# A change to a kernel

A Trainium2 kernel in raw Bass. Each change is traced through the code before it is run; then its result is given, and at the end why.

## The inputs

From the reference program:

~~~python
kernel_name = 'mk_cond_seq_d4_seqx_r8_04f84c'
~~~

The reference program's inputs, by name, type and shape:

~~~text
x: float32 [32, 128, 128]
itok_B_6_14: int32 [32]
condB_dt: float32 [32]
condB_gatescore: float32 [32]
condB_theta: float32 [32]
condB_phi: float32 [32]
L0_cond_ln_g: float32 [128]
L0_cond_ln_b: float32 [128]
L0_cond_subj_emb: float32 [32, 64]
L0_cond_hyp_w1: float32 [64, 128]
L0_cond_hyp_b1: float32 [128]
L0_cond_hyp_w2: float32 [128, 128]
L0_cond_hyp_b2: float32 [128]
L0_cond_sty_w1: float32 [128, 64]
L0_cond_sty_b1: float32 [64]
L0_cond_sty_w2: float32 [64, 256]
L0_cond_sty_b2: float32 [256]
L0_cond_router_w: float32 [128, 8]
L0_cond_exp_w1: float32 [8, 128, 512]
L0_cond_exp_b1: float32 [8, 512]
L0_cond_exp_w2: float32 [8, 512, 128]
L0_cond_exp_b2: float32 [8, 128]
L1_cond_A_grid: float32 [2, 128, 128]
L1_cond_B_grid: float32 [3, 128, 128]
L2_cond_Wq: float32 [128, 128]
L2_cond_bq: float32 [128]
L2_cond_Wk: float32 [128, 128]
L2_cond_bk: float32 [128]
L2_cond_Wv: float32 [128, 128]
L2_cond_bv: float32 [128]
L2_cond_Wo: float32 [128, 128]
L2_cond_bo: float32 [128]
L2_cond_W1: float32 [128, 512]
L2_cond_b1: float32 [512]
L2_cond_W2: float32 [512, 128]
L2_cond_b2: float32 [128]
L2_cond_gamma1: float32 [128]
L2_cond_beta1: float32 [128]
L2_cond_gamma2: float32 [128]
L2_cond_beta2: float32 [128]
~~~

## The kernel

This version passes the check below. Parts that the changes do not touch are left out, as marked.

~~~python
from contextlib import ExitStack
import numpy as np
import concourse.bass as bass
from concourse import mybir
F32 = mybir.dt.float32
F32R = mybir.dt.float32r
BF16 = mybir.dt.bfloat16
I32 = mybir.dt.int32
U32 = mybir.dt.uint32
ALU = mybir.AluOpType
ACT = mybir.ActivationFunctionType
AX = mybir.AxisListType
P = 128
B, T, D = 32, 128, 128
GB = 4
NG = B // GB
GT = GB * T
E, FF = 8, 512
FT = FF // P
NH, DH = 16, 8
RG = 4
HJ = NH // RG
NU = GB * RG
VW = DH + 1
LN_EPS, INORM_EPS = 1e-5, 1e-8
MASKED = -1.0e30
C_DT, C_GATE, C_COS, C_SIN, C_N = 0, 1, 2, 6, 10
TWO_PI_HI, TWO_PI_MID = 6.28125, 0.0019350051879882812
TWO_PI_LO = 2 * np.pi - 6.28125 - 0.0019350051879882812
ROUND = 12582912.0
def derivative_matrices(n):
    g, gg = np.zeros((n, n), np.float32), np.zeros((n, n), np.float32)
    for i in range(1, n - 1):
        g[i, i - 1], g[i, i + 1] = -0.5, 0.5
        gg[i, i - 1], gg[i, i], gg[i, i + 1] = 1, -2, 1
    g[0, :3], g[-1, -3:] = (-1.5, 2, -0.5), (0.5, -2, 1.5)
    gg[0, :4], gg[-1, -4:] = (2, -5, 4, -1), (-1, 4, -5, 2)
    return g, gg
R_B1 = 0
R_LNG, R_LNB, R_HB1, R_HB2, R_SB1, R_SB2 = (R_B1 + E * FT + i for i in range(6))
R_A = R_SB2 + 2
# ... lines 42 to 44 left out
R_N = R_FB1 + FT
N_ROW_LOADS, N_NET_LOADS, N_LATE_LOADS, N_SPREAD, N_ANGLES, N_CONDS = 8, 5, 21, 17, 16, 10
K_ID = 0
K_NEGID = K_ID + P
K_GX = K_NEGID + P
K_GXX = K_GX + P
K_MASK = K_GXX + P
K_MASKT = K_MASK + P
K_IOTA = K_MASKT + P
K_MQ, K_MK = K_IOTA + 1, K_IOTA + 2
K_E8 = K_IOTA + 3
K_GE = K_E8 + 8
K_AE = K_GE + 6
K_BE = K_AE + 8
K_N = K_BE + 8
ACT_HIGH = [*range(1, 12), *range(20, 28)]
POOL_LOW = [*range(4, 12)]
DVE_HIGH = [t for t in range(E * FT) if t not in ACT_HIGH]
DVE_LOW = [t for t in range(E * FT) if t not in POOL_LOW]
# ... lines 64 to 83 left out
    def __init__(self, sem, per):
        self.sem, self.per = sem, per
    def after(self, n, k=None):
        return n * self.per + (self.per if k is None else k)
def cond_seq_kernel(nc, a, out):
    with ExitStack() as ctx:
        def sb(name, shape, dt=F32):
            return ctx.enter_context(nc.sbuf_tensor(name, shape, dt))
        def sb_low(name, shape):
            with nc.sbuf_tensor(name, shape, F32) as full:
                pass
            return full, sb(name + "_low", shape, F32R)
        def bank(name):
            return ctx.enter_context(nc.psum_tensor(name, [P, 512], F32))
        def sem(name):
            return ctx.enter_context(nc.semaphore(name))
        def signal(name, per=1):
            return Signal(sem(name), per)
        def flat(t):
            return t[:].rearrange("p b d -> p (b d)")
# ... lines 104 to 118 left out
        def part(i, n=1):
            return raw[:, i * GT:(i + n) * GT]
        def part3(i):
            return part(i).rearrange("p (b d) -> p b d", b=GB)
# ... lines 123 to 127 left out
        cols = sb("cols", [P, R_N])
# ... lines 129 to 174 left out
        gate_rows = nc.dram_tensor("gate_rows", (2, E, GT), F32).ap()
# ... lines 176 to 201 left out
        halves, ones_v = sem("halves"), sem("ones_v")
        cols_ps, cols_done = sem("cols_ps"), sem("cols_done")
        hot_step, se_ps, se_done = sem("hot_step"), sem("se_ps"), sem("se_done")
        hyp1_ps, hyp1_done, hyp2_ps, hyp2_done = sem("hyp1_ps"), sem("hyp1_done"), sem("hyp2_ps"), sem("hyp2_done")
# ... lines 206 to 230 left out
        gated_done, y_added = signal("gated_done", E), signal("y_added", E - 1)
# ... lines 232 to 258 left out
        def await_(eng, sig, n, k=None):
            if isinstance(n, int) and n < 0:
                return
            eng.wait_ge(sig.sem, sig.after(n, k))
        def apart(eng):
            eng.memset(carrier[:], 0.0)
        def bc(ap, n):
            return ap.unsqueeze(1).broadcast_to([ap.shape[0], n, ap.shape[1]])
        def inner(ap, n):
            return ap.unsqueeze(2).broadcast_to([ap.shape[0], ap.shape[1], n])
        def col(r):
            return cols[:, r:r + 1]
        def free_hidden(eng, n, t):
            if t >= FT:
                await_(eng, exp_ps, n, t - FT + 1)
            else:
                await_(eng, exp_ps, n - 1, E * FT + t - FT + 1)
        def iterations(eng, emit):
            emit(0, 0, back=False, experts=True, pre=True)
            with eng.Fori(0, (NG - 2) // 2) as i:
                for u in range(2):
                    emit(i * 2 + 1 + u, (1 + u) % 2, back=True, experts=True, pre=True)
            emit(NG - 1, (NG - 1) % 2, back=True, experts=True, pre=False)
            emit(NG, NG % 2, back=True, experts=False, pre=False)
        A_Y, A_PDE, A_STATS1, A_NORM1, A_QK = 0, 5, 7, 9, 11
        A_STATS, A_NORM, A_AFFINE = 8, 11, 13
        A_STEPS, NK = 15, NU + 5
        K_INORM, K_ROUTER, K_GATES, K_GATES_T = 0, 10, 12, 18
        STEPS_AT = ((0, 1), (1, 2), (2, 3), (3, 9), (9, 14), (14, NK - 1), (NK - 1, NK))
        A_SPREAD, A_ANGLES = 9, 14
        A_CONTEXT, A_WO, A_STATS2, A_NORM2, A_FFN = 22, 23, 24, 26, 28
        PIECES = ((1,), (2, 3), (), ())
        def steps(at):
            return range(*STEPS_AT[at - A_STEPS]) if 0 <= at - A_STEPS < len(STEPS_AT) else range(0)
        def turned(k):
            b, r_ = divmod(k - (RG - 1 + 5), RG)
            return b if r_ == 0 and 0 <= b < GB else None
        def split(v, raw_, hi, lo, sem_, k):
            v.tensor_copy(hi, raw_).then_inc(sem_, 1)
            v.wait_ge(sem_, k + 1)
            v.tensor_tensor(lo, raw_, hi, ALU.subtract).then_inc(sem_, 1)
        def w1_of(e):
            return slice(e * FF, (e + 1) * FF)
        def split_w1_first(v, e):
            v.wait_ge(w1_in[e > 0], 16)
            split(v, w1[:, w1_of(e)], w1h[:, w1_of(e)], w1l[:, w1_of(e)], w1_split[0], 2 * e)
        def round_w1(act, e):
            act.wait_ge(w1_in[1], 16)
            act.activation(w1h[:, w1_of(e)], w1[:, w1_of(e)], ACT.Identity).then_inc(w1_high, 1)
        def split_w1(pool, e):
            pool.wait_ge(w1_high, e - 1)
            pool.tensor_tensor(w1l[:, w1_of(e)], w1[:, w1_of(e)], w1h[:, w1_of(e)], ALU.subtract).then_inc(w1_split[1], 1)
        def round_w2(act, e):
            act.wait_ge(w2_in[e > 0], 16)
            act.activation(w2h[:, e], w2[:, e], ACT.Identity).then_inc(w2_high, 1)
        def split_w2(pool, e):
            pool.wait_ge(w2_high, e + 1)
            pool.tensor_tensor(w2l[:, e], w2[:, e], w2h[:, e], ALU.subtract).then_inc(w2_split, 1)
        def split_rest(v, i):
            raw_, hi, lo = ((wqe, wqh, wql), (wke, wkh, wkl), (wv, wvh, wvl), (f1, f1h, f1l))[i]
            split(v, raw_[:], hi[:], lo[:], split_w[i // 2], 2 * (i % 2))
        def broadcast_gates(eng, n, p, e):
            if e == 0:
                await_(eng, comb_rowed, n)
            if e >= 2:
                await_(eng, gated_done, n, e - 1)
            else:
                await_(eng, gated_done, n - 1, E - 1 + e)
            eng.dma_start(comb_b[e % 2][:], gate_rows[p, e].partition_broadcast(P)).then_inc(comb_bc[e % 2].sem, 16)
        block = ctx.enter_context(nc.Block())
        @block.sync
        def _(sp):
            def load(dst, src, sem_):
                sp.dma_start(dst, src).then_inc(sem_, 16)
            def load_xa(n):
                first = first_batch(n)
                if not (isinstance(n, int) and n == 0):
                    await_(sp, ln0_xn, n - 1)
                load(xa[:], x_grp(first), xa_in.sem)
            def load_xb(n):
                first = first_batch(n)
                if not (isinstance(n, int) and n == 0):
                    await_(sp, f_done, n - 1)
                load(xb[:], x_grp(first), xb_in.sem)
            def first_batch(n):
                return n * GB if isinstance(n, int) else sp.snap(n * GB)
            def x_grp(first):
                return a["x"][bass.ds(first, GB), :, :].rearrange("b t d -> t b d")
            load_xa(0)
            load(ids_i[:], a["itok_B_6_14"].partition_broadcast(32), ids_in)
            load(subj, a["L0_cond_subj_emb"], ids_in)
            load(rows_a[R_B1:R_B1 + E * FT, :], a["L0_cond_exp_b1"].rearrange("e (t p) -> (e t) p", p=P), rows_in)
            for r, name in ((R_LNG, "L0_cond_ln_g"), (R_LNB, "L0_cond_ln_b")):
                load(rows_a[r:r + 1, :], a[name].unsqueeze(0), rows_in)
            for half in range(2):
                load(rows_a[R_SB1:R_SB1 + 1, 64 * half:64 * half + 64], a["L0_cond_sty_b1"].unsqueeze(0), rows_in)
            load_xa(1)
            r0 = R_A
            load(rows_b[R_B2 - r0:R_B2 - r0 + E, :], a["L0_cond_exp_b2"], late_in)
            for r, name in ((R_G1, "L2_cond_gamma1"), (R_BE1, "L2_cond_beta1"),
                            (R_G2, "L2_cond_gamma2"), (R_BE2, "L2_cond_beta2")):
                load(rows_b[r - r0:r - r0 + 1, :], a[name].unsqueeze(0), late_in)
            load(rows_b[R_FB1 - r0:R_FB1 - r0 + FT, :], a["L2_cond_b1"].rearrange("(r p) -> r p", p=P), late_in)
            for dst, name in ((wq_raw, "L2_cond_Wq"), (wk_raw, "L2_cond_Wk"), (wv[:], "L2_cond_Wv"),
                              (wo[:], "L2_cond_Wo"), (f1[:], "L2_cond_W1")):
                load(dst, a[name], late_in)
            load(bq_row, a["L2_cond_bq"].unsqueeze(0), late_in)
            load(bk_row, a["L2_cond_bk"].unsqueeze(0), late_in)
            for i, name in enumerate(("condB_dt", "condB_gatescore", "condB_theta", "condB_phi")):
                load(cond_in[:, i, :], a[name].partition_broadcast(P), late_in)
            load(ag[:], a["L1_cond_A_grid"].rearrange("c x y -> x c y"), late_in)
            load(bg[:], a["L1_cond_B_grid"].rearrange("c x y -> x c y"), late_in)
            load(fb2_b[:], a["L2_cond_b2"].partition_broadcast(P), stored.sem)
            for dst, name in ((bv_b, "L2_cond_bv"), (bo_b, "L2_cond_bo")):
                load(dst[:], a[name].partition_broadcast(P), late_in)
            load(f2[:], a["L2_cond_W2"].rearrange("(t p) d -> p t d", p=P), f2_in)
            load_xb(0)
            def rows_of_gates(n, p):
                await_(sp, comb_ct, n)
                load(gate_rows[p], comb_t[:], comb_rowed.sem)
            def store(n):
                first = first_batch(n)
                await_(sp, rotated, n)
                sp.dma_start(out[bass.ds(first, GB), :, :].rearrange("b t d -> t b d"),
                             fin[:]).then_inc(stored.sem, 16)
            rows_of_gates(0, 0)
            def emit(g, p, back, experts, pre):
                if pre and not (isinstance(g, int) and g == 0):
                    load_xa(g + 1)
                for e in range(1, E):
                    if experts and e == 2:
                        await_(sp, comb_rowed, g)
                    if experts and e >= 2:
                        broadcast_gates(sp, g, p, e)
                    if e == 3 and back and experts:
                        load_xb(g)
                    if e == 4 and pre:
                        rows_of_gates(g + 1, 1 - p)
                if back:
                    store(g - 1)
            iterations(sp, emit)
            await_(sp, stored, NG)
        @block.scalar
        def _(act):
            act.dma_start(cst[:], a["cst"]).then_inc(cst_in, 16)
            for r, n_, name in ((R_HB1, 1, "L0_cond_hyp_b1"), (R_HB2, 1, "L0_cond_hyp_b2"), (R_SB2, 2, "L0_cond_sty_b2")):
                act.dma_start(rows_a[r:r + n_, :], a[name].rearrange("(r p) -> r p", p=P)).then_inc(rows_in, 16)
            act.dma_start(w1[:, 0:FF], a["L0_cond_exp_w1"][0]).then_inc(w1_in[0], 16)
            for dst, name in ((hw1, "hyp_w1"), (hw2, "hyp_w2"), (sw1, "sty_w1"), (sw2, "sty_w2"), (rw[:], "router_w")):
                act.dma_start(dst, a["L0_cond_" + name]).then_inc(net_in, 16)
            def load_w2(e0, e1):
                act.dma_start(w2[:, e0:e1].rearrange("p e (t d) -> p e t d", d=D),
                              a["L0_cond_exp_w2"][e0:e1].rearrange("e (t p) d -> p e t d", p=P)).then_inc(w2_in[e0 > 0], 16)
            def large_loads():
                act.wait_ge(net_in, 16 * N_NET_LOADS)
                load_w2(0, 1)
                act.dma_start(w1[:, FF:].rearrange("p (e f) -> p e f", f=FF),
                              a["L0_cond_exp_w1"][1:E].rearrange("e d f -> d e f")).then_inc(w1_in[1], 16)
                load_w2(1, E)
            def style_network():
                act.wait_ge(hyp1_ps, 1)
                act.activation(hyp1[:], ps_x[1][:, 0:B], ACT.Relu, bias=col(R_HB1)).then_inc(hyp1_done, 1)
                large_loads()
                act.wait_ge(hyp2_ps, 1)
                act.activation(hyp2[:], ps_c[:, 0:B], ACT.Identity, bias=col(R_HB2)).then_inc(hyp2_done, 1)
                act.wait_ge(sty1_ps, 1)
                act.activation(sty1[:], ps_hid[0][0:64, 0:B], ACT.Relu,
                               bias=cols[0:64, R_SB1:R_SB1 + 1]).then_inc(sty1_done, 1)
                act.wait_ge(style_ps, 2)
                act.activation(sp_a[:], ps_hid[1][:, 0:B], ACT.Identity, bias=col(R_SB2)).then_inc(style_done, 1)
                act.activation(style[:, 1, :], ps_exp[:, 0:B], ACT.Identity, bias=col(R_SB2 + 1)).then_inc(style_done, 1)
                act.wait_ge(soft_v, 1)
                act.activation(sp_c[:], sp_b[:], ACT.Exp).then_inc(soft_a, 1)
                act.wait_ge(soft_a, 1)
                act.activation(sp_b[:], sp_c[:], ACT.Ln, bias=1.0).then_inc(soft_a, 1)
            def prepare(at):
                if at == 1:
                    act.wait_ge(cols_ps, 2)
                    act.activation(cols[:, R_A:R_N], ps_s[:, 0:R_N - R_A], ACT.Identity).then_inc(cols_done, 1)
                if at % FT == FT - 1 and at // FT + 2 < E:
                    round_w2(act, at // FT + 2)
                    if at // FT + 3 < E:
                        round_w1(act, at // FT + 3)
                if at == 0:
                    gap_exponential(0)
                if at == 1:
                    round_w2(act, 1)
                    round_w1(act, 2)
                if at == 2:
                    gates_out(0)
                if at == 4:
                    broadcast_gates(act, 0, 0, 0)
                if at == 5:
                    act.activation(id16[:], ident, ACT.Identity).then_inc(masks, 1)
                    act.activation(mask16[:], cst[:, K_MASK:K_MASK + P], ACT.Identity).then_inc(masks, 1)
                    act.activation(maskT16[:], cst[:, K_MASKT:K_MASKT + P], ACT.Identity).then_inc(masks, 1)
                    act.activation(ones_r[:], ident, ACT.Identity, scale=0.0, bias=1.0).then_inc(masks, 1)
                if at == A_ANGLES:
                    act.wait_ge(angles, N_ANGLES)
                    act.activation(ang[:], ang_r[:], ACT.Sin).then_inc(sines, 1)
            def affine(n):
                await_(act, xn0_t, n)
                await_(act, in_coef, n - 1)
                await_(act, h32_done, n - 1)
                act.activation(h_aff[:], ps_pre[:], ACT.Identity, bias=col(R_LNB), scale=col(R_LNG)).then_inc(haff.sem, 1)
            def gap_exponential(n):
                await_(act, gap_done, n)
                act.activation(gexp[:], gap[:], ACT.Exp).then_inc(gap_exp.sem, 1)
            def gates_out(n):
                await_(act, comb_tp, n)
                await_(act, comb_rowed, n - 1)
                act.activation(comb_t[:], ps_pre[0:E, :], ACT.Identity).then_inc(comb_ct.sem, 1)
            def relu(n, e, j):
                await_(act, hid_ps, n, e * FT + j + 1)
                free_hidden(act, n, e * FT + j)
                if e * FT + j in ACT_HIGH:
                    act.activation(hid_h[:, j, :], ps_hid[j % 2][:], ACT.Relu, bias=col(R_B1 + e * FT + j))
                act.activation(hid[:, j, :], ps_hid[j % 2][:], ACT.Relu,
                               bias=col(R_B1 + e * FT + j)).then_inc(hid_done.sem, 1)
            def layernorm_affine(n, which):
                await_(act, xn_t[which], n)
                act.activation(hn[:], ps_c[:], ACT.Identity, bias=col(R_BE1 + 2 * which),
                               scale=col(R_G1 + 2 * which)).then_inc(hn_done[which].sem, 1)
            def qk_low(n, j, which):
                await_(act, qk_ps, n, 2 * j + which + 1)
                if j >= 1:
                    await_(act, qk_done, n, 2 * j - 1 + which)
                act.activation(lo_part[which][:], ps_x[which][:], ACT.Identity, bias=qk_mb[:, which, j:j + 1],
                               scale=cst[:, K_MQ + which:K_MQ + which + 1]).then_inc(qk_lo.sem, 1)
            def exponential(n, u):
                await_(act, x_ps, n, u + 1)
                if u >= 2:
                    await_(act, pv_done, n, u - 1)
                act.activation(flat(pt[u % 2]), ps_x[u % 2][:], ACT.Exp).then_inc(exp_done.sem, 1)
            def values_out(n, b):
                await_(act, pv_done, n, RG * (b + 1))
                if b >= 1:
                    await_(act, pv_turned, n, b)
                act.activation(pvt[:], ps_c[:], ACT.Identity).then_inc(pv_out.sem, 1)
            def context_out(n):
                await_(act, cx_t, n)
                act.activation(cxt[:], ps_c[:], ACT.Identity).then_inc(cxt_done.sem, 1)
            def gelu(n, j):
                await_(act, f1_ps, n, j + 1)
                act.activation(gl[:, j, :], ps_x[j % 2][:], ACT.Gelu, bias=col(R_FB1 + j)).then_inc(gelu_done.sem, 1)
            def emit(g, p, back, experts, pre):
                n, m = g - 1, g + 1
                for s in range(E):
                    for j in range(FT):
                        at = s * FT + j
                        if experts and at == 5:
                            broadcast_gates(act, g, p, 1)
                        if experts:
                            relu(g, s, j)
                        if isinstance(g, int) and g == 0:
                            prepare(at)
                        if back and at == A_NORM1:
                            layernorm_affine(n, 0)
                        if back and A_QK <= at < A_QK + HJ:
                            qk_low(n, at - A_QK, 0)
                            qk_low(n, at - A_QK, 1)
                        if pre and at == A_AFFINE:
                            affine(m)
                        for k in steps(at):
                            if back and turned(k + 1) is not None:
                                values_out(n, turned(k + 1))
                            if back and 2 <= k < NU + 2:
                                exponential(n, k - 2)
                            if pre and k == K_GATES:
                                gap_exponential(m)
                            if pre and k == K_GATES_T:
                                gates_out(m)
# ... lines 531 to 538 left out
            act.wait_ge(cols_ps, 1)
            act.activation(cols[:, 0:R_A], ps_s[:, 0:R_A], ACT.Identity).then_inc(cols_done, 1)
            act.wait_ge(cols_done, 1)
            affine(0)
            style_network()
# ... lines 544 to 546 left out
        def _(pool):
            G = nc.gpsimd
# ... lines 549 to 552 left out
            def rsqrt(n, ve, rs, mv, eps, s_mv, s_ve, s_rs, reader):
                await_(pool, s_mv, n)
                G.tensor_tensor(ve[:], mv[:, :, 1], eps[:], ALU.add).then_inc(s_ve.sem, 1)
                await_(pool, s_ve, n)
                if reader is not None:
                    await_(pool, reader, n - 1)
                G.tensor_tensor(rs[:], ve[:], neg_half[:], ALU.pow).then_inc(s_rs.sem, 1)
            def pre_root(n):
                rsqrt(n, ve0, rs0, mv0, ln_eps, ln0_mv, ln0_ve, ln0_rs, ln0_xn)
            def inorm_coefficients(n):
                rsqrt(n, vei, rsi, mvi, inorm_eps, in_mv, in_ve, in_rs, None)
                if isinstance(n, int) and n == 0:
                    pool.wait_ge(soft_v, 3)
                G.tensor_copy(sty_g[:], style[:, :, bass.ds(n * GB, GB)]).then_inc(in_styled.sem, 1)
# ... lines 567 to 576 left out
                def grid(ins):
                    nonlocal k
                    k += 1
                    ins.then_inc(grids, 1)
                    pool.wait_ge(grids, k)
# ... lines 582 to 592 left out
            def add_expert(n, p, e):
                await_(pool, gated_done, n, e + 1)
                if e >= 2:
                    await_(pool, y_added, n, e - 1)
                G.tensor_tensor(y_t[p][:], y_t[p][:], gated[e % 2][:], ALU.add).then_inc(y_added.sem, 1)
            def hidden_low(n, t):
                await_(pool, hid_done, n, t + 1)
                j = t % FT
                G.tensor_tensor(hid_l[:, j, :], hid[:, j, :], hid_h[:, j, :], ALU.subtract).then_inc(hid_low_g.sem, 1)
            def pde_products(n):
                await_(pool, f_done, n)
                for dst, grid_ in ((v_, bg[:, 0, :]), (bf, bg[:, 1, :])):
                    G.tensor_tensor(dst[:], f[:], bc(grid_, GB), ALU.mult).then_inc(pde_pool.sem, 1)
            def conditions(n):
                G.tensor_copy(cond_g[:], cond[:, bass.ds(n * GB, GB), :]).then_inc(cond_ready.sem, 1)
            def norm_root(n, which):
                rsqrt(n, ven, rsn, mvn, ln_eps, ln_mv[which], ln_ve[which], ln_rs[which], None)
            def minus_maximum(n, u):
                await_(pool, mx_done, n, u + 1)
                if u >= 2:
                    await_(pool, x_ps, n, u - 1)
                G.tensor_tensor(dg[u % 2][:], bc(negid, HJ), inner(mx[u % 2][:], T), ALU.mult).then_inc(dg_done.sem, 1)
            def input_and_bias(n):
                await_(pool, x1in_done, n)
                G.tensor_tensor(xbo[:], x1in[:], bc(bo_b[:], GB), ALU.add).then_inc(xbo_done.sem, 1)
            def blend_so_far(n):
                await_(pool, xa2_done, n)
                G.tensor_tensor(x2b[:], xa2[:], bc(fb2_b[:], GB), ALU.add).then_inc(x2b_step.sem, 1)
                await_(pool, x2b_step, n, 1)
                G.tensor_tensor(x2b[:], x2b[:], x1in[:], ALU.subtract).then_inc(x2b_step.sem, 1)
                await_(pool, x2b_step, n, 2)
                G.tensor_tensor(x2b[:], x2b[:], inner(cond_g[:, :, C_GATE], D), ALU.mult).then_inc(x2b_step.sem, 1)
                await_(pool, x2b_step, n, 3)
                G.tensor_tensor(x2b[:], x2b[:], x1in[:], ALU.add).then_inc(sofar_done.sem, 1)
# ... lines 627 to 630 left out
                def coef(c, m):
                    v = cond_g[:, :, c:c + 4 if m == 1 else c + 3:m]
                    return v.unsqueeze(2).broadcast_to([P, GB, D // 4, 4 // m])
# ... lines 634 to 640 left out
            def emit(g, p, back, experts, pre):
# ... lines 642 to 644 left out
                for s in range(E):
                    for j in range(FT):
# ... lines 647 to 649 left out
                        if experts and j == 3 and s >= 2:
                            add_expert(g, p, s - 1)
                        if isinstance(g, int) and g == 0 and j == 0:
                            if s + 1 < E:
                                split_w2(pool, s + 1)
# ... lines 655 to 684 left out
                if back and (pre or not experts):
                    rotate(n)
                if isinstance(g, int) and g == 0:
                    pool.wait_ge(conds, N_CONDS)
            pre_root(0)
# ... lines 690 to 696 left out
        def _(dve):
            V = nc.vector
            def one_hot():
                dve.wait_ge(cst_in, 16)
                dve.wait_ge(ids_in, 32)
                V.tensor_copy(ids_f[:], ids_i[:]).then_inc(hot_step, 1)
                dve.wait_ge(hot_step, 1)
                V.tensor_scalar(onehot[:], ids_f[:], cst[0:32, K_IOTA:K_IOTA + 1], None, ALU.is_equal).then_inc(hot_step, 1)
                dve.wait_ge(se_ps, 1)
                V.tensor_copy(se[:], ps_x[0][0:64, 0:B]).then_inc(se_done, 1)
            def softplus():
                dve.wait_ge(style_done, 2)
                V.scalar_tensor_tensor(sp_b[:], sp_a[:], -1.0, sp_a[:], ALU.mult, ALU.min).then_inc(soft_v, 1)
                dve.wait_ge(soft_a, 2)
                V.scalar_tensor_tensor(sp_c[:], sp_a[:], 0.0, sp_b[:], ALU.max, ALU.add).then_inc(soft_v, 1)
                dve.wait_ge(soft_v, 2)
                V.tensor_scalar(style[:, 0, :], sp_c[:], 1e-8, None, ALU.add).then_inc(soft_v, 1)
# ... lines 714 to 728 left out
            def bias_columns():
                dve.wait_ge(bias_ps, 1)
                V.tensor_copy(qk_b[:].rearrange("p w j -> p (w j)"), ps_s[:, 0:2 * HJ]).then_inc(bias_done, 1)
                dve.wait_ge(bias_done, 1)
                V.tensor_tensor(qk_mb[:], qk_b[:], inner(cst[:, K_MQ:K_MQ + 2], HJ), ALU.mult).then_inc(bias_done, 1)
            def rotation_angles():
                k = 0
                def step(ins):
                    nonlocal k
                    k += 1
                    ins.then_inc(angles, 1)
                    dve.wait_ge(angles, k)
# ... lines 741 to 751 left out
            def conditions():
                dve.wait_ge(sines, 1)
                for c, src in ((C_DT, cond_in[:, 0, :]), (C_GATE, cond_in[:, 1, :]), (C_COS, ang[:, 2, :]),
                               (C_COS + 1, ang[:, 2, :]), (C_COS + 2, ang[:, 3, :]), (C_COS + 3, ang[:, 3, :]),
                               (C_SIN, ang[:, 0, :]), (C_SIN + 2, ang[:, 1, :])):
                    V.tensor_copy(cond[:, :, c], src).then_inc(conds, 1)
                for c, src in ((C_SIN + 1, ang[:, 0, :]), (C_SIN + 3, ang[:, 1, :])):
                    V.tensor_scalar(cond[:, :, c], src, -1.0, None, ALU.mult).then_inc(conds, 1)
            def prepare(at):
                if at == A_SPREAD - 1:
                    spread_qk()
                if at == A_SPREAD + 4:
                    bias_columns()
                if at == A_ANGLES - 1:
                    rotation_angles()
                if at == A_ANGLES + 1:
                    conditions()
                if at in (A_SPREAD + 1, A_SPREAD + 2):
                    split_rest(dve, at - A_SPREAD - 1)
            def hidden_split(n, t):
                e, j = divmod(t, FT)
                if t in DVE_HIGH + DVE_LOW:
                    await_(dve, hid_done, n, t + 1)
                if t in DVE_HIGH:
                    V.tensor_copy(hid_h[:, j, :], hid[:, j, :]).then_inc(hid_high.sem, 1)
                    await_(dve, hid_high, n, DVE_HIGH.index(t) + 1)
                if t in DVE_LOW:
                    V.tensor_tensor(hid_l[:, j, :], hid[:, j, :], hid_h[:, j, :], ALU.subtract).then_inc(hid_low.sem, 1)
            def mean_var(n, src, st, mv, s_stats, s_mv):
                for b in range(GB):
                    V.bn_stats(st[:, b, :], src(b)).then_inc(s_stats.sem, 1)
                await_(dve, s_stats, n)
                apart(nc.vector)
                for b in range(GB):
                    V.bn_aggr(mv[:, b, :], st[:, b, :]).then_inc(s_mv.sem, 1)
            def normalize(dst, src, mv, rs):
                for b in range(GB):
                    ins = V.tensor_scalar(dst[:, b, :], src[:, b, :], mv[:, b, 0:1], rs[:, b:b + 1],
                                          ALU.subtract, ALU.mult)
                return ins
            def pre_stats(n):
                await_(dve, xa_in, n)
                await_(dve, ln0_ve, n - 1)
                mean_var(n, lambda b: xa[:, b, :], st0, mv0, ln0_stats, ln0_mv)
            def pre_normalize(n):
                await_(dve, ln0_rs, n)
                await_(dve, ln0_mv, n)
                await_(dve, xn0_t, n - 1)
                normalize(xn, xa, mv0, rs0).then_inc(ln0_xn.sem, 1)
            def inorm_stats(n):
                await_(dve, haff, n)
                mean_var(n, lambda b: h_aff[:, b * T:(b + 1) * T], sti, mvi, in_stats, in_mv)
            def inorm_apply(n):
                await_(dve, in_coef, n)
                await_(dve, logits, n - 1)
                for b in range(GB):
                    t = slice(b * T, (b + 1) * T)
                    ins = V.tensor_scalar(h32[:, t], h_aff[:, t], in_s[:, b:b + 1], in_t[:, b:b + 1], ALU.mult, ALU.add)
                ins.then_inc(h32_done.sem, 1)
            def h_high(n, p):
                await_(dve, h32_done, n)
                await_(dve, hid_ps, n - 2)
                V.tensor_copy(hh[p][:], h32[:]).then_inc(hh_done.sem, 1)
            def h_low(n, p):
                await_(dve, hh_done, n)
                V.tensor_tensor(hl[p][:], h32[:], hh[p][:], ALU.subtract).then_inc(h_split.sem, 1)
            def top_two(n):
                await_(dve, logits, n)
                V.tensor_copy(lg[:].rearrange("p b e -> p (b e)"), ps_pre[:, 0:GB * E]).then_inc(lg_copied.sem, 1)
                await_(dve, lg_copied, n)
                apart(nc.vector)
                for b in range(GB):
                    V.max(top[:, b, :], lg[:, b, :]).then_inc(topped.sem, 1)
                await_(dve, topped, n)
                V.tensor_tensor(gap[:], top[:, :, 1], top[:, :, 0], ALU.subtract).then_inc(gap_done.sem, 1)
                for b in range(GB):
                    ins = V.max_index(top_i[:, b, :], top[:, b, :], lg[:, b, :])
                ins.then_inc(topi_done.sem, 1)
            def gates_of_two(n):
                await_(dve, topi_done, n)
                V.tensor_copy(top_f[:], top_i[:, :, 0:2].rearrange("p b k -> p k b")).then_inc(gate_step.sem, 1)
                await_(dve, gap_exp, n)
                V.tensor_scalar(gsum[:], gexp[:], 1.0, None, ALU.add).then_inc(gate_step.sem, 1)
                await_(dve, gate_step, n, 2)
                V.reciprocal(gates[:, 0, :], gsum[:]).then_inc(gate_step.sem, 1)
                await_(dve, gate_step, n, 3)
                V.tensor_tensor(gates[:, 1, :], gates[:, 0, :], gexp[:], ALU.mult).then_inc(gate_step.sem, 1)
                for k in range(2):
                    V.tensor_tensor(pick[:, k], inner(top_f[:, k, :], E), bc(cst[:, K_E8:K_E8 + E], GB),
                                    ALU.is_equal).then_inc(gate_step.sem, 1)
                await_(dve, gate_step, n, 6)
                V.tensor_tensor(pick[:], pick[:], gates[:].unsqueeze(3).broadcast_to([P, 2, GB, E]),
                                ALU.mult).then_inc(gate_step.sem, 1)
                await_(dve, gate_step, n, 7)
                await_(dve, comb_tp, n - 1)
                V.tensor_tensor(comb[:], pick[:, 0], pick[:, 1], ALU.add).then_inc(comb_done.sem, 1)
            def gate(n, p, e):
                await_(dve, exp_ps, n, (e + 1) * FT)
                await_(dve, comb_bc[e % 2], n, 16 * (e // 2 + 1))
                if e >= 1:
                    dst = gated[e % 2]
                    if e >= 3:
                        await_(dve, y_added, n, e - 2)
                    else:
                        await_(dve, y_added, n - 1)
                else:
                    dst = y_t[p]
                V.scalar_tensor_tensor(dst[:], ps_exp[:], col(R_B2 + e), comb_b[e % 2][:],
                                       ALU.add, ALU.mult).then_inc(gated_done.sem, 1)
            def pde(n, piece):
                if piece == 0:
                    await_(dve, y_back, n)
                    await_(dve, xb_in, n)
                    V.tensor_tensor(flat(f), ps_c[:], flat(xb), ALU.add).then_inc(f_done.sem, 1)
                    await_(dve, f_done, n)
                if piece == 1:
                    V.tensor_tensor(rb[:], f[:], bc(g_b2[:], GB), ALU.mult).then_inc(pde_v.sem, 1)
                    V.tensor_tensor(ua[:], f[:], bc(ag[:, 0, :], GB), ALU.mult).then_inc(pde_v.sem, 1)
                    await_(dve, pde_v, n, 1)
                    V.tensor_tensor(u_[:, :, 1:D - 1], rb[:, :, 2:D], rb[:, :, 0:D - 2], ALU.subtract).then_inc(pde_v.sem, 1)
                if piece == 2:
                    V.tensor_tensor(eu[:], edges(rb, 3), cst[:, K_GE:K_GE + 6].rearrange("p (s k) -> p s k", s=2)
                                    .unsqueeze(1).broadcast_to([P, GB, 2, 3]), ALU.mult).then_inc(pde_v.sem, 1)
                    await_(dve, pde_v, n, 4)
                    V.tensor_reduce(u_[:, :, 0:D:D - 1], eu[:], AX.X, ALU.add).then_inc(pde_v.sem, 1)
                    await_(dve, pde_v, n, 5)
                    V.tensor_tensor(u_[:], u_[:], ua[:], ALU.subtract).then_inc(u_done.sem, 1)
                if piece == 3:
                    V.tensor_tensor(wp[:], f[:], bc(g_p[:], GB), ALU.mult).then_inc(pde_v.sem, 1)
                    V.tensor_tensor(wm[:], f[:], bc(g_m[:], GB), ALU.mult).then_inc(pde_v.sem, 1)
                if piece == 4:
                    await_(dve, pde_v, n, 7)
                    V.tensor_tensor(w_[:, :, 1:D - 1], wp[:, :, 2:D], wm[:, :, 0:D - 2], ALU.add).then_inc(pde_v.sem, 1)
                    V.tensor_tensor(ew[:], edges(f, 4), g_edge[:].unsqueeze(1).broadcast_to([P, GB, 2, 4]),
                                    ALU.mult).then_inc(pde_v.sem, 1)
                    await_(dve, pde_v, n, 9)
                    V.tensor_reduce(w_[:, :, 0:D:D - 1], ew[:], AX.X, ALU.add).then_inc(pde_v.sem, 1)
                    await_(dve, pde_pool, n)
                    V.tensor_tensor(w_[:, :, 1:D - 1], w_[:, :, 1:D - 1], bf[:, :, 1:D - 1], ALU.subtract).then_inc(pde_v.sem, 1)
                if piece == 5:
                    await_(dve, pde_v, n)
                    await_(dve, pde_ps, n)
                    V.tensor_tensor(flat(df), ps_s[:], flat(w_), ALU.add).then_inc(df_done.sem, 1)
                    await_(dve, df_done, n)
                    await_(dve, cond_ready, n)
                    for b in range(GB):
                        V.scalar_tensor_tensor(fn[:, b, :], df[:, b, :], cond_g[:, b, C_DT:C_DT + 1], f[:, b, :],
                                               ALU.mult, ALU.add).then_inc(fn_done.sem, 1)
                    await_(dve, fn_done, n)
                    V.tensor_scalar(x1in[:], fn[:], 0.0, None, ALU.max).then_inc(x1in_done.sem, 1)
            def edges(t, w):
                v = t[:]
                return bass.AP(v.tensor, v.offset, [list(v.ap[0]), list(v.ap[1]), [D - w, 2], [1, w]])
            def norm_stats(n, which):
                src = (x1in, xa2)[which]
                await_(dve, (x1in_done, xa2_done)[which], n)
                mean_var(n, lambda b: src[:, b, :], stn, mvn, ln_stats[which], ln_mv[which])
            def norm_apply(n, which):
                await_(dve, ln_rs[which], n)
                await_(dve, ln_mv[which], n)
                if which == 1:
                    await_(dve, xn_t[0], n)
                normalize(xn0, (x1in, xa2)[which], mvn, rsn).then_inc(ln_xn[which].sem, 1)
            def norm_split(n, which):
                await_(dve, hn_done[which], n)
                V.tensor_copy(hnh[:], hn[:]).then_inc(hnh_done[which].sem, 1)
                await_(dve, hnh_done[which], n)
                V.tensor_tensor(hnl[:], hn[:], hnh[:], ALU.subtract).then_inc(hn_split[which].sem, 1)
            def qk_out(n, j, which):
                await_(dve, qk_lo, n, 2 * j + which + 1)
                dst = (qs, ks)[which]
                V.scalar_tensor_tensor(dst[:, j].rearrange("p b t -> p (b t)"), ps_x[which][:], qk_b[:, which, j:j + 1],
                                       lo_part[which][:], ALU.add, ALU.subtract).then_inc(qk_done.sem, 1)
            def v_out(n):
                await_(dve, v_ps, n)
                V.tensor_tensor(vs[:, :, :, 0:DH], ps_c[:].rearrange("p (b h d) -> p b h d", b=GB, d=DH),
                                bv_b[:].rearrange("p (h d) -> p h d", d=DH).unsqueeze(1).broadcast_to([P, GB, NH, DH]),
                                ALU.add).then_inc(v_done.sem, 1)
            def maximum(n, u):
                await_(dve, s_ps, n, u + 1)
                if u >= 2:
                    await_(dve, dg_done, n, u - 1)
                V.tensor_reduce(mx[u % 2][:], ps_s[:].rearrange("p (j t) -> p j t", j=HJ), AX.X, ALU.max).then_inc(mx_done.sem, 1)
            def context(n, b):
                await_(dve, pv_turned, n, b + 1)
                c = ps_pre[:].rearrange("p (i j d) -> p i j d", i=RG, d=32)
                V.reciprocal(rden[:], c[:, :, :, DH]).then_inc(rden_done.sem, 1)
                await_(dve, rden_done, n, b + 1)
                V.tensor_tensor(cx[:, b, :].rearrange("p (j i d) -> p i j d", i=RG, d=DH), c[:, :, :, 0:DH],
                                rden[:].unsqueeze(3).broadcast_to([P, RG, HJ, DH]), ALU.mult).then_inc(cx_done.sem, 1)
            def residual_1(n):
                await_(dve, wo_ps, n)
                await_(dve, xbo_done, n)
                V.tensor_tensor(flat(xa2), ps_s[:], flat(xbo), ALU.add).then_inc(xa2_done.sem, 1)
            def blend(n):
                await_(dve, f2_ps, n)
                await_(dve, sofar_done, n)
                for b in range(GB):
                    V.scalar_tensor_tensor(res[:, b, :], ps_s[:, b * D:(b + 1) * D], cond_g[:, b, C_GATE:C_GATE + 1],
                                           x2b[:, b, :], ALU.mult, ALU.add).then_inc(res_done.sem, 1)
            def emit(g, p, back, experts, pre):
                n, m = g - 1, g + 1
                for s in range(E):
                    for j in range(FT):
                        at = s * FT + j
                        if experts and j == 2 and s >= 1:
                            gate(g, p, s - 1)
                        if experts and at >= 1:
                            hidden_split(g, at - 1)
                        if isinstance(g, int) and g == 0:
                            prepare(at)
                        if back and at == A_Y:
                            pde(n, 0)
                        if back and A_Y + 2 <= at < A_Y + 6:
                            pde(n, at - A_Y - 1)
                        if back and at == A_PDE + 1:
                            pde(n, 5)
                        if back and at == A_STATS1:
                            norm_stats(n, 0)
                        if back and at == A_NORM1 - 1:
                            norm_apply(n, 0)
                        if back and at == A_QK - 1:
                            norm_split(n, 0)
                        if back and at == A_QK:
                            v_out(n)
                        if back and A_QK <= at < A_QK + HJ:
                            qk_out(n, at - A_QK, 0)
                            qk_out(n, at - A_QK, 1)
                        if pre and at == A_STATS:
                            pre_stats(m)
                        if pre and at == A_NORM:
                            pre_normalize(m)
                        for k in steps(at):
                            if back and k < NU:
                                maximum(n, k)
                            if pre and k == K_INORM:
                                inorm_stats(m)
                            if pre and k == K_INORM + 4:
                                inorm_apply(m)
                            if pre and k == K_INORM + 5:
                                h_high(m, 1 - p)
                            if pre and k == K_INORM + 6:
                                h_low(m, 1 - p)
                            if back and turned(k) is not None:
                                context(n, turned(k))
                            if pre and k == K_ROUTER:
                                top_two(m)
                            if pre and k == K_GATES + 1:
                                gates_of_two(m)
                        if back and at == A_WO:
                            residual_1(n)
                        if back and at == A_STATS2:
                            norm_stats(n, 1)
                        if back and at == A_NORM2 - 1:
                            norm_apply(n, 1)
                        if back and at == A_FFN - 1:
                            norm_split(n, 1)
                if experts:
                    hidden_split(g, E * FT - 1)
                    gate(g, p, E - 1)
                if back:
                    blend(n)
            pre_stats(0)
            pre_normalize(0)
            one_hot()
            inorm_stats(0)
            split_w1_first(dve, 0)
            softplus()
            inorm_apply(0)
            h_high(0, 0)
            h_low(0, 0)
            top_two(0)
            split_w1_first(dve, 1)
            gates_of_two(0)
            iterations(dve, emit)
        @block.tensor
        def _(pe):
            def three(o, wh, wl, xh, xl, start=True, stop=True):
                pe.matmul(o, wh, xh, start=start, stop=False)
                pe.matmul(o, wh, xl, start=False, stop=False)
                return pe.matmul(o, wl, xh, start=False, stop=stop)
            def style_network():
                pe.wait_ge(hot_step, 2)
                pe.wait_ge(net_in, 16 * N_NET_LOADS)
                pe.matmul(ps_x[0][0:64, 0:B], subj, onehot[:], start=True, stop=True).then_inc(se_ps, 1)
                pe.wait_ge(se_done, 1)
                pe.matmul(ps_x[1][:, 0:B], hw1, se[:], start=True, stop=True).then_inc(hyp1_ps, 1)
                pe.wait_ge(hyp1_done, 1)
                pe.matmul(ps_c[:, 0:B], hw2, hyp1[:], start=True, stop=True).then_inc(hyp2_ps, 1)
                pe.wait_ge(hyp2_done, 1)
                pe.matmul(ps_hid[0][0:64, 0:B], sw1, hyp2[:], start=True, stop=True).then_inc(sty1_ps, 1)
                pe.wait_ge(sty1_done, 1)
                pe.matmul(ps_hid[1][:, 0:B], sw2[:, 0:D], sty1[:], start=True, stop=True).then_inc(style_ps, 1)
                pe.matmul(ps_exp[:, 0:B], sw2[:, D:2 * D], sty1[:], start=True, stop=True).then_inc(style_ps, 1)
                pe.wait_ge(style_done, 2)
            def prepare(at):
                if at == 0:
                    pe.wait_ge(late_in, 16 * N_LATE_LOADS)
                    pe.transpose(ps_s[:, 0:R_N - R_A], rows_b, ident[0:R_N - R_A, 0:R_N - R_A]).then_inc(cols_ps, 1)
                if at == 2:
                    gates_transpose(0, False)
                if at == A_SPREAD + 3:
                    pe.wait_ge(spread, N_SPREAD)
                    pe.wait_ge(cols_done, 2)
                    for which, row in enumerate((bqe, bke)):
                        for j in range(HJ):
                            mm = pe.matmul(ps_s[:, which * HJ + j:which * HJ + j + 1], row[:, j * P:(j + 1) * P],
                                           ones1[:, 0:1], start=True, stop=True)
                    mm.then_inc(bias_ps, 1)
                if at == E * FT - 1:
                    pe.wait_ge(masks, 4)
                    pe.wait_ge(split_w[0], 4)
                    pe.wait_ge(split_w[1], 4)
                    pe.wait_ge(f2_in, 16)
            def pre_transpose(n):
                await_(pe, ln0_xn, n)
                await_(pe, comb_ct, n - 1)
                for b in range(GB):
                    mm = pe.transpose(ps_pre[:, b * T:(b + 1) * T], xn[:, b, :], ident)
                mm.then_inc(xn0_t.sem, 1)
            def router(n, back):
                await_(pe, h32_done, n)
                await_(pe, haff, n)
                if back:
                    await_(pe, cx_done, n - 2, 1)
                for b in range(GB):
                    mm = pe.matmul(ps_pre[:, b * E:(b + 1) * E], h32[:, b * T:(b + 1) * T], rw[:],
                                   start=True, stop=True)
                mm.then_inc(logits.sem, 1)
            def gates_transpose(n, back):
                await_(pe, comb_done, n)
                await_(pe, lg_copied, n)
                if back:
                    await_(pe, cx_done, n - 2, 3)
                for b in range(GB):
                    mm = pe.transpose(ps_pre[0:E, b * T:(b + 1) * T], comb[:, b, :], ident)
                mm.then_inc(comb_tp.sem, 1)
            def hidden(n, p, e, j):
                if e == 0 and j == 0:
                    await_(pe, h_split, n)
                if isinstance(n, int) and n == 0 and j == 0:
                    if e < 2:
                        pe.wait_ge(w1_split[0], 2 * (e + 1))
                    else:
                        pe.wait_ge(w1_split[1], e - 1)
                evicted(pe, n, e, j - 2)
                w = slice(e * FF + j * P, e * FF + (j + 1) * P)
                three(ps_hid[j % 2][:], w1h[:, w], w1l[:, w], hh[p][:], hl[p][:]).then_inc(hid_ps.sem, 1)
            def evicted(eng, n, e, j):
                if j < 0:
                    e, j = e - 1, j + FT
                if e < 0:
                    n, e = n - 1, E - 1
                await_(eng, hid_done, n, e * FT + j + 1)
            def expert_out(n, e, j):
                if isinstance(n, int) and n == 0 and j == 0:
                    pe.wait_ge(w2_split, e + 1)
                if j == 0 and e >= 1:
                    await_(pe, gated_done, n, e)
                elif j == 0:
                    await_(pe, gated_done, n - 1)
                t = e * FT + j
                if t in DVE_LOW:
                    await_(pe, hid_low, n, DVE_LOW.index(t) + 1)
                else:
                    await_(pe, hid_low_g, n, POOL_LOW.index(t) + 1)
                w = slice(j * D, (j + 1) * D)
                three(ps_exp[:], w2h[:, e, w], w2l[:, e, w], hid_h[:, j, :], hid_l[:, j, :],
                      start=(j == 0), stop=(j == FT - 1)).then_inc(exp_ps.sem, 1)
            def y_transpose(n, p):
                await_(pe, y_added, n)
                for b in range(GB):
                    mm = pe.transpose(ps_c[:, b * D:(b + 1) * D], y_t[p][:, b * T:(b + 1) * T], ident)
                mm.then_inc(y_back.sem, 1)
            def pde_rows(n):
                await_(pe, u_done, n)
                await_(pe, pde_pool, n, 1)
                pe.matmul(ps_s[:], cst[:, K_GX:K_GX + P], flat(u_), start=True, stop=False)
                pe.matmul(ps_s[:], cst[:, K_GXX:K_GXX + P], flat(v_), start=False, stop=True).then_inc(pde_ps.sem, 1)
            def norm_transpose(n, which):
                await_(pe, ln_xn[which], n)
                await_(pe, (f_done, cxt_done)[which], n)
                for b in range(GB):
                    mm = pe.transpose(ps_c[:, b * T:(b + 1) * T], xn0[:, b, :], ident)
                mm.then_inc(xn_t[which].sem, 1)
            def project_v(n):
                await_(pe, hn_split[0], n)
                for b in range(GB):
                    t = slice(b * T, (b + 1) * T)
                    mm = three(ps_c[:, b * D:(b + 1) * D], hnh[:, t], hnl[:, t], wvh[:], wvl[:])
                mm.then_inc(v_ps.sem, 1)
            def project_qk(n, j):
                for which, (wh, wl) in enumerate(((wqh, wql), (wkh, wkl))):
                    if j >= 1:
                        await_(pe, qk_done, n, 2 * j - 1 + which)
                    w = slice(j * P, (j + 1) * P)
                    three(ps_x[which][:], wh[:, w], wl[:, w], hnh[:], hnl[:]).then_inc(qk_ps.sem, 1)
            def head_scores(o, lhs, rhs, b, i):
                r = slice(32 * i, 32 * i + 32)
                for j in range(HJ):
                    mm = pe.matmul(o[:, j * T:(j + 1) * T], lhs[r, j, b, :], rhs[r, j, b, :],
                                   start=False, stop=(j == HJ - 1), skip_group_check=True)
                return mm
            def scores(n, u):
                b, i = divmod(u, RG)
                if u == 0:
                    await_(pe, df_done, n)
                    await_(pe, qk_done, n)
                else:
                    await_(pe, mx_done, n, u)
                pe.matmul(ps_s[:], id16[:], bc(mask16[:], HJ), start=True, stop=False, skip_group_check=True)
                head_scores(ps_s, qs, ks, b, i).then_inc(s_ps.sem, 1)
            def scores_turned(n, u):
                b, i = divmod(u, RG)
                if u >= 2:
                    await_(pe, exp_done, n, u - 1)
                o = ps_x[u % 2]
                pe.matmul(o[:], id16[:], bc(maskT16[:], HJ), start=True, stop=False, skip_group_check=True)
                head_scores(o, ks, qs, b, i)
            def less_maximum(n, u):
                await_(pe, dg_done, n, u + 1)
                pe.matmul(ps_x[u % 2][:], ones_r[:], flat(dg[u % 2]), start=False, stop=True,
                          skip_group_check=True).then_inc(x_ps.sem, 1)
# ... lines 1175 to 1196 left out
            def context_transpose(n):
                await_(pe, cx_done, n)
                for b in range(GB):
                    mm = pe.transpose(ps_c[:, b * T:(b + 1) * T], cx[:, b, :], ident)
                mm.then_inc(cx_t.sem, 1)
            def project_out(n):
                await_(pe, cxt_done, n)
                await_(pe, mx_done, n)
                for b in range(GB):
                    mm = pe.matmul(ps_s[:, b * D:(b + 1) * D], cxt[:, b * T:(b + 1) * T], wo[:], start=True, stop=True)
                mm.then_inc(wo_ps.sem, 1)
# ... lines 1208 to 1216 left out
            def ffn_out(n):
                await_(pe, gelu_done, n)
                await_(pe, xa2_done, n)
                for b in range(GB):
                    for j in range(FT):
                        mm = pe.matmul(ps_s[:, b * D:(b + 1) * D], gl[:, j, b * T:(b + 1) * T], f2[:, j, :],
                                       start=(j == 0), stop=(j == FT - 1))
                mm.then_inc(f2_ps.sem, 1)
            def keep_clock():
                for _ in range(6):
                    pe.matmul(ps_hid[0][:], id16[:], bc(mask16[:], HJ), start=True, stop=True)
# ... lines 1228 to 1238 left out
            def emit(g, p, back, experts, pre):
                n, m = g - 1, g + 1
                for s in range(E):
                    for j in range(FT):
                        at = s * FT + j
                        if experts:
# ... lines 1245 to 1247 left out
                            if j == FT - 1 and s < E - 1:
                                expert_out(g, s, 0)
                        if isinstance(g, int) and g == 0:
                            prepare(at)
                        if back and at == A_Y:
# ... lines 1253 to 1292 left out
def kernel(**inputs):
# ... lines 1294 to 1297 left out
    for name, value in list(inputs.items()) + [("cst", shape_constants())]:
        v = np.ascontiguousarray(value)
        arrays["in_" + name] = v
        args[name] = nc.dram_tensor("in_" + name, v.shape, mybir.dt.from_np(v.dtype), kind="ExternalInput").ap()
    out = nc.dram_tensor("out", (B, T, D), F32, kind="ExternalOutput").ap()
# ... lines 1303 to 1306 left out
~~~

## The check

Each version is built for the chip and then run in the instruction-level simulator with its race detector on. The run must end, and the outputs must be finite and agree with the reference within bounds. A version can fail by a data race, a semaphore race, a deadlock, NaN or inf, wrong values, a read of memory that it has not written, or a refusal by the build. The simulator fills memory that was never written with NaN and refuses most reads of bytes that still belong to an earlier tile. The race detector takes semaphore waits and drains, with what follows from them, as order. Queue order serves between TensorE's matmuls and transposes, except in the row-tile case below; on another engine it does not order a compute instruction's write after an earlier compute instruction's read, whatever the distance. It also counts as data races, when nothing orders them, two engines on one PSUM bank and 32-partition quadrant, reads included; two matmuls from different row tiles of one tiling mode into one bank and quadrant; and two Pool instructions in which different Q7 cores both read or both write the same 16 partitions, the cores being counted from each operand's start partition. A wait on an engine's compute instruction covers its earlier compute instructions. Most reads of SBUF or PSUM bytes last written under another tensor's name are refused, padding included.

## Change 1, to the kernel above

~~~diff
--- before.py
+++ after.py
@@ -432,7 +432,7 @@
                 act.wait_ge(soft_a, 1)
                 act.activation(sp_b[:], sp_c[:], ACT.Ln, bias=1.0).then_inc(soft_a, 1)
             def prepare(at):
-                if at == 1:
+                if at == 4:
                     act.wait_ge(cols_ps, 2)
                     act.activation(cols[:, R_A:R_N], ps_s[:, 0:R_N - R_A], ACT.Identity).then_inc(cols_done, 1)
                 if at % FT == FT - 1 and at // FT + 2 < E:
@@ -1045,7 +1045,7 @@
                 pe.matmul(ps_exp[:, 0:B], sw2[:, D:2 * D], sty1[:], start=True, stop=True).then_inc(style_ps, 1)
                 pe.wait_ge(style_done, 2)
             def prepare(at):
-                if at == 0:
+                if at == 3:
                     pe.wait_ge(late_in, 16 * N_LATE_LOADS)
                     pe.transpose(ps_s[:, 0:R_N - R_A], rows_b, ident[0:R_N - R_A, 0:R_N - R_A]).then_inc(cols_ps, 1)
                 if at == 2:
~~~

### Trace

1. Hunk 1: in ACT's `prepare`, the copy of `ps_s[:, 0:R_N - R_A]` into `cols[:, R_A:R_N]` (wait `cols_ps` 2, increment `cols_done`) moves from at 1 to at 4. Hunk 2: in PE's `prepare`, the transpose of `rows_b` into `ps_s` (wait `late_in` 16*21, increment `cols_ps`) moves from at 0 to at 3. No shape, count or bank changes.

2. Does the move make a cycle? PE at 3 waits only for SP's late loads, which SP issues without waiting for expert work. ACT runs `relu` for at 4 first, then waits `cols_ps` 2. That relu needs hid_ps 5 and, by `free_hidden`, exp_ps 1. The hidden tile for at 4 waits hid_done 3, and expert 0's first output needs tile 0 split. None of these needs cols_done 2. PE waits for `cols_done` 2 only at A_SPREAD + 3 = 12, after ACT's at 4. PE's `gates_transpose(0, False)` at 2 now precedes the transpose; it writes ps_pre and waits on DVE's comb_done, which needs gap_exp from ACT at 0. No cycle appears.

3. Is bank ps_s still safe? Its first use copied `cols[:, 0:R_A]` on ACT before `affine(0)`. The transpose at 3 comes later, after hidden tiles whose path passes through affine and `style_network`. The next printed writer is the bias matmul at 12, behind `pe.wait_ge(cols_done, 2)`. `spread_qk` is left out, but as a DVE setup step at 8 its only known tie is the `spread` semaphore. The bank is ordered by those lines.

4. Who reads `cols[:, R_A:R_N]`? `layernorm_affine` and `gelu` read it on ACT in later groups, with many cross-engine waits between. The early foreign reader is DVE: `gate` reads `col(R_B2 + e)`, and R_B2 belongs to the second block, since rows_b is filled at `R_B2 - r0` with r0 = R_A. The first gate runs at s = 1, j = 2, so at 6: `gate(0, 0, 0)`. Nothing there waits on `cols_done`.

5. Before the change, what ordered it? gate 0 waits exp_ps 4. Expert output t = 3 needs hid_low for tile 3, and DVE's split of tile 3 awaits hid_done 4. relu of at 2 and 3 follow the cols copy of at 1 on ACT, so hid_done 4 covers it. No direct wait existed; the order came through that chain.

6. After the change, ACT's order is relu 4, cols copy, `broadcast_gates(act, 0, 0, 0)`, then at 5 another broadcast and relu 5. Only hid_done 6 or later covers the copy. DVE at 5 calls `hidden_split(0, 4)`: hid_done 5, from relu 4, before the copy. At 6, `gate` is placed before `hidden_split(g, at - 1)`, so hid_done 6 is awaited only afterwards.

7. Does exp_ps 4 imply hid_done 6 through PE? Output t = 3 itself needs only hid_low of tile 3. The PE queue could carry more: hidden tile t waits hid_done t - 1, so tile 6 gives 5 and tile 7 would give 6. The lines placing outputs 1 to 3 are partly left out; the printed `expert_out(g, s, 0)` at j = FT - 1 puts output 0 in slot 3, and printed waits name no need for tile 7 before output 3. On the printed lines hid_done 5 is the bound.

8. Does comb_bc close it? `await_(dve, comb_bc[0], 0, 16)` waits for a DMA issued from ACT after the copy. That DMA waits for comb_rowed, an SP transfer, and not for the activation. The Trainium skill's PSUM page states that sequencer-side work waits only for earlier engine instructions to be dispatched, not completed. So issuing the DMA behind the activation does not show that the write has finished; its semaphore speaks for its own bytes. For e = 0 no y_added wait applies.

9. Later gates: gate 1 at 10 follows hidden_split 8, hid_done 9, so it is covered. Only gate 0 is exposed.

10. Forecast: ACT's write of `cols[:, R_A:R_N]` and DVE's first gate read have no semaphore path on the printed lines, which is a data race. In simulated time the copy probably lands early, so NaN is less likely to be seen first. The remaining doubt is the left-out PE ordering and the DMA path through comb_bc.

Verdict before the run: it fails with a data race (chance of passing: 17 in 100).

### Result

The version failed with a data race.

~~~text
RaceCondition: Single-core race (core 0)
READ(cols) without proper synchronization with prior op WRITE(cols) which is Activation instruction #39, but this READ is only synchronized with Activation instructions through #34.
Prior Instruction I-306 : ACT Activation wait:S[cols_ps]>=2 out=[dt.float32@cols_set+39:[[55, 128], [1, 16]]] in=[dt.float32@ps_s_set:[[512, 128], [1, 16]], 0, 1, 0] func=ActivationFunctionType.Identity  update:S[cols_done]++1
Current Instruction I-2415 : DVE TensorScalarPtr wait:S[comb_bc0]>=16 out=[dt.float32@y_t0_set:[[512, 128], [1, 512]]] in=[dt.float32@ps_exp_set:[[512, 128], [1, 512]], dt.float32@cols_set+39:[[55, 128], [1, 1]], dt.float32@comb_b0_set:[[512, 128], [1, 512]]] op0=AluOpType.add reverse0=False op1=AluOpType.mult reverse1=False apply_transpose=False is_tensor_scalar_addr=False is_scalar_tensor_tensor=True is_tensor_tensor_scan=False negate_second_output=False  update:S[gated_done]++1
~~~

## Trying a fix

Steps 4 to 10 found it: I-306 is ACT's copy into `cols[:, R_A:R_N]`, I-2415 DVE's `gate(0, 0, 0)`. The read is synchronized through Activation #34; the copy is #39. `comb_bc0` at 16 cannot bridge that, so `gate` needs `cols_done` 2.

~~~diff
--- before.py
+++ after.py
@@ -847,4 +847,6 @@
                 V.tensor_tensor(comb[:], pick[:, 0], pick[:, 1], ALU.add).then_inc(comb_done.sem, 1)
             def gate(n, p, e):
+                if isinstance(n, int) and n == 0 and e == 0:
+                    dve.wait_ge(cols_done, 2)
                 await_(dve, exp_ps, n, (e + 1) * FT)
                 await_(dve, comb_bc[e % 2], n, 16 * (e // 2 + 1))
~~~

The second `cols_done` increment belongs to the copy itself, so the wait orders the first gate after it; later gates follow on DVE. No count changes. The copy needs only relu 4 and the transpose, which wait for DVE work before this gate, so no cycle is expected. The remaining risk is a second fault behind left-out lines, such as a use of `ps_s` that the later transpose meets; `spread_qk` is unprinted. Chance of passing: 91 in 100.

The patched version passed the check.

The run confirms that the added `cols_done` wait orders the copy before `gate`, without a deadlock; the patched version was not run on a chip. It cures the fault and keeps both moves, giving up only gate 0's freedom to start before the copy ends. DVE's `prepare` at 5 could hold the same wait.

## Why change 1 failed

A write on one engine and a read on another need a semaphore path, and a wait on an engine's compute instruction covers, of that engine's own compute, only that instruction and its earlier ones. Before the change the copy at 1 lay ahead of the relu of at 3, whose `hid_done` 4 DVE awaited for tile 3. At 4 the copy lies behind that relu, and `gate` awaits no later ACT count: tile 4 is in neither `DVE_HIGH` nor `DVE_LOW`, so `hidden_split(0, 4)` waits for nothing. On a chip (not run) the engines synchronize only through semaphores, as the Trainium skill's architecture page says, so a late copy would give `gate` a wrong bias.

The trace in hindsight. The forecast was right. Steps 4 to 6 decided it: the reader, the lost chain through `hid_done`, and an awaited count that falls short of the copy. Step 7 rested on left-out PE lines and step 3 on the left-out `spread_qk`; the message settles the doubt of steps 7 and 8, that PE or the DMA path might cover the copy, and the patched version's pass shows no fault on `ps_s`. Steps 6, 7 and 9 are wrong in a detail: `ACT_HIGH` and `POOL_LOW` both hold tiles 4 to 11, so DVE's `hidden_split` awaits nothing for them. The waits on `hid_done` 5 and 6 in step 6 do not exist, and the bound in step 7 is 4, not 5. That fits #34, the relu of at 3: the two roundings of at 3 and the two activations of the relu of at 4 are #35 to #38. Step 9's wait on `hid_done` 9 does not exist either; gate 1 is covered through `exp_ps` 8, since output 7 waits for `hid_low_g` 4 and Pool's split of tile 7 awaits `hid_done` 8.

To carry over. When a write is moved later on its engine, find each reader on another engine and recount which awaited increment on a compute instruction of the writer's queue still lies behind the write (a DMA's increment does not count); an order that came only through neighbouring compute instructions is lost once the write moves past the last of them that the reader awaits.
